# A change to a kernel

A Trainium2 kernel in raw Bass. Each change is traced through the code before it is run; then its result is given, and at the end why.

## The inputs

From the reference program:

~~~python
kernel_name = 'mk_seq_postln_d1_jaxref_r8_13f5da'
~~~

The reference program's inputs, by name, type and shape:

~~~text
L0_attn_hidden_states: float32 [2, 512, 512]
L0_attn_w_in: float32 [1284, 512]
L0_attn_conv_w: float32 [768, 4]
L0_attn_conv_b: float32 [768]
L0_attn_A_log: float32 [4]
L0_attn_D: float32 [4]
L0_attn_dt_bias: float32 [4]
L0_attn_w_out: float32 [512, 512]
L0_attn_ln1_w: float32 [512]
L0_attn_ln2_w: float32 [512]
L0_attn_gate_w: float32 [1792, 512]
L0_attn_up_w: float32 [1792, 512]
L0_attn_down_w: float32 [512, 1792]
L0_ffn_w_gate: float32 [8, 170, 64]
L0_ffn_w_up: float32 [8, 170, 64]
L0_ffn_w_down: float32 [8, 64, 170]
~~~

## The kernel

This version passes the check below. Parts that the changes do not touch are left out, as marked.

~~~python
from contextlib import ExitStack
import numpy as np
import concourse.bass as bass
from concourse import mybir
F32 = mybir.dt.float32
F32R = mybir.dt.float32r
BF16 = mybir.dt.bfloat16
ALU = mybir.AluOpType
ACT = mybir.ActivationFunctionType
P = 128
BATCH, SEQ, D = 2, 512, 512
TOK = BATCH * SEQ
TILES = TOK // P
CPB = SEQ // P
KT = D // P
HEADS = 4
CONV = 6
TAPS = 4
# ... lines 19 to 24 stand in the diff
OR = P // OCT
OM = -(-OH // OR)
OHP = OM * OR
OCT_N = OCT * OH * OD
IN_BLOCKS = 5
STREAM = IN_BLOCKS + NJ + NJ // 2
SERIES = 7
# ... lines 32 to 52 left out
def build(nc, x_rows, params, w_stream, w_out, oct_raw, out):
    sign = octonion_signs()
    with ExitStack() as ctx:
        def sem(name):
            return ctx.enter_context(nc.semaphore(name))
        def sb(name, shape, dt=F32, scope=ctx):
            return scope.enter_context(nc.sbuf_tensor(name, shape, dt))
        xr = sb("xr", [P, TILES, D])
        AH = sb("AH", [P, KT, TOK], F32R)
        AL = sb("AL", [P, KT, TOK], F32R)
        ident = sb("ident", [P, P])
# ... lines 64 to 66 left out
        veps = sb("veps", [P, 2, 1])
        bn = sb("bn", [P, 2, 6])
        mv = sb("mv", [P, 2, 2])
        rln = sb("rln", [P, 2, 1])
        oscale = sb("oscale", [P, 3])
        oth = sb("oth", [P, 2, 3])
        asum = sb("asum", [P, 3])
        gbuf = sb("gbuf", [P, 2, SEQ])
        late = ExitStack()
        wraw = sb("wraw", [P, 2, 2 * D], F32, late)
        WH = sb("WH", [P, 2, 2 * D], F32R, late)
        WL = sb("WL", [P, 2, 2 * D], F32R, late)
        mix = ExitStack()
        ZT = sb("ZT", [P, KT, TOK], F32, mix)
        XBC = sb("XBC", [P, CONV, TOK], F32, mix)
        par = sb("par", [P, C_END], F32, mix)
# ... lines 83 to 89 stand in the diff
        wdtL = sb("wdtL", [P, KT, HEADS], F32R, mix)
        U = sb("U", [P, P], F32, mix)
        ones = sb("ones", [P, P], F32, mix)
        strict = sb("strict", [P, P], F32, mix)
        onesR = sb("onesR", [P, P], F32R, mix)
        strictR = sb("strictR", [P, P], F32R, mix)
        identB = sb("identB", [P, P], BF16, mix)
        nmask = sb("nmask", [P, P], BF16, mix)
        v = sb("v", [P, TILES, HEADS], F32, mix)
        sp_e = sb("sp_e", [P, TILES, HEADS], F32, mix)
        sp_s = sb("sp_s", [P, TILES, HEADS], F32, mix)
        sp_2 = sb("sp_2", [P, TILES, HEADS], F32, mix)
        sp_p = sb("sp_p", [P, TILES, HEADS], F32, mix)
        dt = sb("dt", [P, TILES, HEADS], F32, mix)
        a = sb("a", [P, TILES, HEADS], F32, mix)
# ... lines 105 to 129 stand in the diff
        mlp.close()
        late.close()
        FH = sb("FH", [P, OM, TOK], F32R)
        FL = sb("FL", [P, OM, TOK], F32R)
        GU = sb("GU", [P, 2, KT, OCT * OHP], F32R)
        DN = sb("DN", [P, OCT, OM, OD], F32R)
        ps = [ctx.enter_context(nc.psum_tensor(f"ps{n}", [P, D], F32)) for n in range(8)]
# ... lines 137 to 140 left out
        w_in = [sem(f"w_in{n}") for n in range(2)]
        wo_in = sem("wo_in")
        oct_in = sem("oct_in")
        table_out = sem("table_out")
        gu_in, dn_in = sem("gu_in"), sem("dn_in")
        y_out = sem("y_out")
        zeroed, masks = sem("zeroed"), sem("masks")
        masks_r = sem("masks_r")
        w_hi, w_lo = sem("w_hi"), sem("w_lo")
        wo_hi, wo_lo = sem("wo_hi"), sem("wo_lo")
        sq1, r1, xn1, tr1, hi1, lo1 = (sem(n) for n in ("sq1", "r1", "xn1", "tr1", "hi1", "lo1"))
        sq2, r2, xn2, tr2, hi2, lo2 = (sem(n) for n in ("sq2", "r2", "xn2", "tr2", "hi2", "lo2"))
        wdt_hi, wdt_lo = sem("wdt_hi"), sem("wdt_lo")
# ... lines 154 to 161 stand in the diff
        gate_ps, up_ps, gate_act, unit = sem("gate_ps"), sem("up_ps"), sem("gate_act"), sem("unit")
        h_hi, h_lo, down_used = sem("h_hi"), sem("h_lo"), sem("down_used")
        acc_ps, res2, ln = sem("acc_ps"), sem("res2"), sem("ln")
        x_new, tr3, hi3, lo3 = sem("x_new"), sem("tr3"), sem("hi3"), sem("lo3")
        fgate_ps, fup_ps, fgate_act, funit, f_hi, f_lo = (
            sem(n) for n in ("fgate_ps", "fup_ps", "fgate_act", "funit", "f_hi", "f_lo"))
        eps_added = [sem("eps_added1"), sem("eps_added2")]
        var_ready, rln_ready = [sem("var3"), sem("var4")], [sem("rln3"), sem("rln4")]
        facc_ps, y_rows = sem("facc_ps"), sem("y_rows")
        cw = par[:, C_CW:C_CB].rearrange("p (c k) -> p c k", k=TAPS)
        ln_row = [par[:, C_LN1:C_LN1 + D], par[:, C_LN2:C_LN2 + D]]
        def f(ap):
            return ap.bitcast(F32)
        def tile(n):
            return slice(n * P, (n + 1) * P)
        def half(n):
            return slice(n * SEQ, (n + 1) * SEQ)
        def heads(ap):
            return ap.unsqueeze(2).broadcast_to([P, HEADS, P])
        def over_heads(ap):
            return ap.unsqueeze(1).broadcast_to([P, HEADS, P])
        IN_UNITS = IN_BLOCKS * 4
        CONV_UNITS = CONV * 2
        def in_unit(u):
            return u // 4, (u // 2) % 2, u % 2
        def n_states(c):
            return sum(1 for e in range(c) if e % CPB < CPB - 1)
        def n_carried(c):
            return sum(1 for e in range(c) if e % CPB)
        SP_ALL = 12 + SERIES
# ... lines 192 to 199 stand in the diff
            return (IN_BLOCKS + e) // 2 + 1
        def wait_w_used(eng, n):
            if n < 0:
                return
            if n < IN_BLOCKS:
                eng.wait_ge(proj, 4 * (n + 1))
            elif n < IN_BLOCKS + NJ:
                eng.wait_ge(up_ps, 2 * (n - IN_BLOCKS + 1))
            else:
                eng.wait_ge(down_used, n - IN_BLOCKS - NJ + 1)
        def hi_of(act, i, ready, done, bank):
            act.wait_ge(ready, i + 1)
            act.activation(AH[:, :, tile(i)], bank[:, :].rearrange("p (t q) -> p t q", t=KT), ACT.Copy
                           ).then_inc(done, 1)
        def lo_of(dve, i, hi, done, bank):
            dve.wait_ge(hi, i + 1)
            dve.tensor_tensor(AL[:, :, tile(i)], bank[:, :].rearrange("p (t q) -> p t q", t=KT),
                              f(AH[:, :, tile(i)]), ALU.subtract).then_inc(done, 1)
        block = ctx.enter_context(nc.Block())
        @block.sync
        def _(sync):
# ... lines 221 to 233 left out
            sync.dma_start(oraw[:, :, :], oct_raw.rearrange("m p n -> p m n")).then_inc(oct_in, 16)
            for n in range(2, IN_BLOCKS):
                load_w(n)
            for e in range(2):
                n = IN_BLOCKS + e
# ... lines 239 to 245 stand in the diff
                sync.dma_start(dn_table[s], t[:, 2, :]).then_inc(table_out, 16)
            for n in range(IN_BLOCKS, IN_BLOCKS + 2):
                sync.wait_ge(wo_lo, n - IN_BLOCKS + 1)
                sync.dma_start(wraw[:, n % 2, :], w_stream[n]
                               ).then_inc(w_in[n % 2], 16)
            sync.wait_ge(lo2, TILES)
# ... lines 252 to 270 left out
        def _(pool):
# ... lines 272 to 288 left out
            def split_w(n):
                pool.wait_ge(w_hi, n + 1)
                pool.tensor_tensor(WL[:, n % 2, :], wraw[:, n % 2, :], f(WH[:, n % 2, :]), ALU.subtract
                                   ).then_inc(w_lo, 1)
            def rstd_of(which, i, sq, r):
                pool.wait_ge(sq, i + 1)
                pool.tensor_tensor(rstd[:, which, i:i + 1], sumsq[:, which, i:i + 1], half_pow[:, 1:2], ALU.add
                                   ).then_inc(eps_added[which], 1)
                pool.wait_ge(eps_added[which], i + 1)
                pool.tensor_tensor(rstd[:, which, i:i + 1], rstd[:, which, i:i + 1], half_pow[:, 0:1], ALU.pow
                                   ).then_inc(r, 1)
            def rln_of(i, ve, re):
                pool.wait_ge(ve, i + 1)
                pool.tensor_tensor(rln[:, i % 2, :], veps[:, i % 2, :], half_pow[:, 0:1], ALU.pow).then_inc(re, 1)
            for i in range(TILES):
# ... lines 304 to 356 stand in the diff
                split_w(n)
            for i in range(TILES):
                rln_of(i, var_ready[0], rln_ready[0])
            for n in range(2 * OM):
                hf, m = divmod(n, OM)
# ... lines 362 to 367 left out
        def _(act):
            def w_hi_of(n):
                act.wait_ge(w_in[n % 2], 16 * w_loads(n))
                wait_w_used(act, n - 2)
                act.activation(WH[:, n % 2, :], wraw[:, n % 2, :], ACT.Copy).then_inc(w_hi, 1)
# ... lines 373 to 393 left out
            def conv_silu(u):
                b, hf, g = in_unit(u)
                act.wait_ge(tap, (TAPS - 1) * (u + 1))
                act.activation(XBC[:, 2 * b + g, half(hf)], pre[:, u % 2, :], ACT.Silu).then_inc(conv_act, 1)
            for u in range(CONV_UNITS):
                if u == 4:
# ... lines 400 to 451 stand in the diff
                if i:
                    act.wait_ge(sq2, i)
                else:
                    act.wait_ge(sq1, TILES)
# ... lines 456 to 481 stand in the diff
            for j in range(1, NJ):
                w_hi_of(IN_BLOCKS + j + 1)
                gate(2 * j, 2 * j)
                gate(2 * j + 1, 2 * j + 1)
# ... lines 486 to 512 left out
        def _(pe):
            def three(out_ap, sH, sL, mH, mL, start, stop):
                pe.matmul(out_ap, sH, mH, start=start, stop=False)
                pe.matmul(out_ap, sH, mL, start=False, stop=False)
                return pe.matmul(out_ap, sL, mH, start=False, stop=stop)
# ... lines 518 to 526 left out
            def in_proj(u):
                b, hf, g = in_unit(u)
                if u % 4 == 0:
                    pe.wait_ge(w_lo, b + 1)
                if b == 0:
                    pe.wait_ge(lo1, CPB * (hf + 1))
                if u >= 6:
                    if u - 6 < CONV_UNITS:
                        pe.wait_ge(tap, (TAPS - 1) * (u - 5))
                    else:
                        pe.wait_ge(z_act, u - 5 - CONV_UNITS)
                for t in range(KT):
                    w = slice((g * KT + t) * P, (g * KT + t + 1) * P)
                    mm = three(ps[u % 6][:, :], WH[:, b % 2, w], WL[:, b % 2, w],
                               AH[:, t, half(hf)], AL[:, t, half(hf)], t == 0, t == KT - 1)
                mm.then_inc(proj, 1)
# ... lines 543 to 547 left out
            turn1(5)
            in_proj(1)
            turn1(6)
            turn1(7)
# ... lines 552 to 589 stand in the diff
                pe.wait_ge(att, c + 1)
# ... lines 591 to 611 stand in the diff
                if i:
# ... lines 613 to 618 stand in the diff
                mm.then_inc(o_ps, 1)
            def turn2(i):
# ... lines 621 to 642 stand in the diff
                        mm = three(ps[2 * pair + g][:, :], WH[:, slot, w], WL[:, slot, w],
                                   AH[:, t, half(hf)], AL[:, t, half(hf)], t == 0, t == KT - 1)
                    mm.then_inc(done, 1)
            for j in range(NJ):
# ... lines 647 to 677 stand in the diff
                turn3(i)
            for n in range(2 * OM):
                hf, m = divmod(n, OM)
                if n == 0:
                    pe.wait_ge(gu_in, 16 * OCT * OCT)
                    pe.wait_ge(lo3, CPB)
# ... lines 684 to 712 left out
        def _(dve):
            def scaled_rows(i, rows, which, r, made):
                dve.wait_ge(r, i + 1)
                if which == 0 and i >= 2:
                    dve.wait_ge(tr1, i - 1)
                if which == 1 and i >= 2:
                    dve.wait_ge(tr2, i - 1)
                dve.scalar_tensor_tensor(out=xn[:, i % 2, :], in0=rows, scalar=rstd[:, which, i:i + 1],
                                         in1=ln_row[which], op0=ALU.mult, op1=ALU.mult).then_inc(made, 1)
# ... lines 722 to 734 left out
            def conv_taps(u):
                b, hf, g = in_unit(u)
                dve.wait_ge(conv0, u + 1)
                for k in range(1, TAPS):
# ... lines 739 to 741 left out
                    dve.scalar_tensor_tensor(out=o, in0=ps[u % 6][:, 0:SEQ - k],
                                             scalar=cw[:, 2 * b + g, TAPS - 1 - k:TAPS - k], in1=o,
                                             op0=ALU.mult, op1=ALU.add).then_inc(tap, 1)
            done = [0]
            def step(ins):
                done[0] += 1
                ins.then_inc(sp, 1)
# ... lines 749 to 755 stand in the diff
                                              op0=ALU.mult, op1=ALU.min))
            def softplus_rest():
                dve.wait_ge(sp_exp, 2)
                step(dve.tensor_scalar(sp_2[:, :, :], sp_e[:, :, :], 2.0, None, ALU.add))
# ... lines 760 to 771 left out
                step(dve.scalar_tensor_tensor(out=a[:, :, :], in0=dt[:, :, :], scalar=-1.0,
                                              in1=negA[:, :].unsqueeze(1).broadcast_to([P, TILES, HEADS]),
                                              op0=ALU.mult, op1=ALU.mult))
                step(dve.tensor_copy(aH[:, :, :], a[:, :, :]))
                step(dve.tensor_tensor(aL[:, :, :], a[:, :, :], f(aH[:, :, :]), ALU.subtract))
# ... lines 777 to 783 stand in the diff
            dve.wait_ge(abs_ps, 1)
            dve.tensor_scalar(oscale[:, :], ps[7][:, 0:3], 1.0 / OCT_N, None, ALU.mult).then_inc(tern, 1)
            dve.wait_ge(tern, 1)
            dve.tensor_scalar(oth[:, 0, :], oscale[:, :], 0.5, None, ALU.mult).then_inc(th, 1)
            dve.tensor_scalar(oth[:, 1, :], oscale[:, :], -0.5, None, ALU.mult).then_inc(th, 1)
            dve.wait_ge(th, 2)
            for n in range(3):
                dve.tensor_scalar(tpos[:, n, :], oraw[:, n, :], oth[:, 0, n:n + 1], None, ALU.is_gt
# ... lines 792 to 815 stand in the diff
                dve.wait_ge(s_ps, n_states(c) + 1)
                if c % CPB == 0:
                    if c:
                        dve.wait_ge(y_ps, c)
                    dve.tensor_copy(S[:, :, :].rearrange("p h q -> p (h q)"), ps[5][:, :]).then_inc(s_new, 1)
                    return
# ... lines 822 to 843 stand in the diff
                    dve.wait_ge(sq2, i - 1)
                    dve.wait_ge(xn2, i - 1)
                    dve.wait_ge(res1, i - 1)
                dve.tensor_tensor(hrow[:, i % 2, :], ps[6][:, :], xr[:, i, :], ALU.add).then_inc(h_rows, 1)
# ... lines 848 to 871 stand in the diff
            lo_of(dve, TILES - 1, hi2, lo2, ps[7])
            for n in range(1, 2 * NJ):
                mlp_unit(n, n)
            for j in range(NJ):
                dve.wait_ge(h_hi, j + 1)
                dve.tensor_tensor(AL[:, j % 4, :], hraw[:, j, :], f(AH[:, j % 4, :]), ALU.subtract
                                  ).then_inc(h_lo, 1)
            links = [0]
            def link(ins):
# ... lines 881 to 902 stand in the diff
                dve.wait_ge(fup_ps, n + 1)
                dve.scalar_tensor_tensor(out=gbuf[:, n % 2, :], in0=ps[2 * (n % 2) + 1][:, :],
                                         scalar=oscale[:, 1:2], in1=gbuf[:, n % 2, :],
                                         op0=ALU.mult, op1=ALU.mult).then_inc(funit, 1)
            for i in range(TILES):
# ... lines 908 to 914 stand in the diff
    import numpy as np
    import concourse.bacc as bacc
    from concourse.bass_utils import run_bass_kernel_spmd as run
    c = np.ascontiguousarray
    x = c(L0_attn_hidden_states).reshape(TOK, D)
    w_in, gate_w, up_w, down_w, w_out = (np.asarray(w) for w in (
# ... lines 921 to 925 left out
    order = [(D, D + P), (D + 2 * P, D + 3 * P), (D + 4 * P, D + 5 * P), (0, P), (2 * P, 3 * P)]
    blocks = [pair(group(w_in, m), group(w_in, n)) for m, n in order]
    blocks += [pair(group(gate_w, j * P), group(up_w, j * P)) for j in range(NJ)]
    down = down_w.T.reshape(NJ // 2, 2, P, D).transpose(0, 2, 1, 3).reshape(NJ // 2, P, 2 * D)
# ... lines 930 to 959 left out
~~~

## The check

Each version is built for the chip and then run in the instruction-level simulator with its race detector on. The run must end, and the outputs must be finite and agree with the reference within bounds. A version can fail by a data race, a semaphore race, a deadlock, NaN or inf, wrong values, a read of memory that it has not written, or a refusal by the build. The simulator fills memory that was never written with NaN and refuses most reads of bytes that still belong to an earlier tile.

## Change 1, to the kernel above

~~~diff
--- before.py
+++ after.py
@@ -19,6 +19,7 @@
 INTER = 1792
 NJ = INTER // P
 EPS = 1e-5
+CARRIED = TILES - BATCH
 OCT = 8
 OD = D // OCT
 OH = 170
@@ -83,7 +84,6 @@
         WOH = sb("WOH", [P, KT, D], F32R, mix)
         WOL = sb("WOL", [P, KT, D], F32R, mix)
         xn = sb("xn", [P, 2, D], F32, mix)
-        hrow = sb("hrow", [P, 2, D], F32, mix)
         pre = sb("pre", [P, 2, SEQ], F32, mix)
         junk = sb("junk", [P, D], F32, mix)
         wdtH = sb("wdtH", [P, KT, HEADS], F32R, mix)
@@ -105,25 +105,24 @@
         aH = sb("aH", [P, TILES, HEADS], F32R, mix)
         aL = sb("aL", [P, TILES, HEADS], F32R, mix)
         negA = sb("negA", [P, HEADS], F32, mix)
-        ssd = ExitStack()
-        RH = sb("RH", [P, 2, HEADS, P], F32R, ssd)
-        RL = sb("RL", [P, 2, HEADS, P], F32R, ssd)
-        LT = sb("LT", [P, HEADS, P], F32, ssd)
-        EC = sb("EC", [P, HEADS, P], F32, ssd)
-        CE = sb("CE", [P, HEADS, P], F32, ssd)
-        XW = sb("XW", [P, HEADS, P], F32, ssd)
-        AT = sb("AT", [P, HEADS, P], F32, ssd)
-        XBr = sb("XBr", [P, 2, P], F32, ssd)
-        S = sb("S", [P, HEADS, P], F32, ssd)
-        wend = sb("wend", [P, HEADS], F32, ssd)
-        yt = sb("yt", [P, HEADS, P], F32, ssd)
-        yg = sb("yg", [P, HEADS, P], F32, ssd)
-        ssd.close()
+        wend = sb("wend", [P, TILES, HEADS], F32, mix)
+        gdec = sb("gdec", [P, CARRIED, HEADS], F32, mix)
+        RH = sb("RH", [P, 2, HEADS, P], F32R, mix)
+        RL = sb("RL", [P, 2, HEADS, P], F32R, mix)
+        first = ExitStack()
+        dtT = sb("dtT", [HEADS, TOK], F32, first)
+        first.close()
+        LT = sb("LT", [P, TILES, HEADS, P], F32, mix)
+        EC = sb("EC", [P, CARRIED, HEADS, P], F32, mix)
         ter = ExitStack()
         oraw = sb("oraw", [P, 3, OHP * 4], F32, ter)
         tpos = sb("tpos", [P, 3, OHP * 4], F32, ter)
-        tneg = sb("tneg", [P, 3, OHP * 4], F32, ter)
         ter.close()
+        hrow = sb("hrow", [P, 2, D], F32, mix)
+        XW = sb("XW", [P, 2, HEADS, P], F32, mix)
+        XBr = sb("XBr", [P, 2, 2, P], F32, mix)
+        S = sb("S", [P, HEADS, P], F32, mix)
+        yg = sb("yg", [P, 2, HEADS, P], F32, mix)
         mix.close()
         mlp = ExitStack()
         hraw = sb("hraw", [P, NJ, TOK], F32, mlp)
@@ -154,8 +153,9 @@
         proj, conv0, tap, conv_act, z_act = (sem(n) for n in ("proj", "conv0", "tap", "conv_act", "z_act"))
         dt_ps, sp_exp, sp = sem("dt_ps"), sem("sp_exp"), sem("sp")
         abs_sum, abs_ps, tern, th = sem("abs_sum"), sem("abs_ps"), sem("tern"), sem("th")
-        r_made, decay_ps, xb_ps, cb_ps = sem("r_made"), sem("decay_ps"), sem("xb_ps"), sem("cb_ps")
-        decay_exp, xb_rows, att, w_end = sem("decay_exp"), sem("xb_rows"), sem("att"), sem("w_end")
+        dtT_ps, dtT_in = sem("dtT_ps"), sem("dtT_in")
+        r_made, lt_ps, ec_ps, xb_ps, cb_ps = (sem(n) for n in ("r_made", "lt_ps", "ec_ps", "xb_ps", "cb_ps"))
+        lt_exp, ec_exp, xb_rows, att, ends = (sem(n) for n in ("lt_exp", "ec_exp", "xb_rows", "att", "ends"))
         ce_made, xw_made, y_ps, s_ps, s_new = (sem(n) for n in ("ce_made", "xw_made", "y_ps", "s_ps", "s_new"))
         y_skip, y_gate, y_hi, y_lo = sem("y_skip"), sem("y_gate"), sem("y_hi"), sem("y_lo")
         o_ps, h_rows, res1 = sem("o_ps"), sem("h_rows"), sem("res1")
@@ -192,8 +192,6 @@
         def residual(pool, c):
             pool.wait_ge(h_rows, c + 1)
             pool.tensor_tensor(xr[:, c, :], xr[:, c, :], hrow[:, c % 2, :], ALU.add).then_inc(res1, 1)
-        def absj():
-            return pre[:, :, :].rearrange("p a q -> p (a q)")[:, 0:OHP * 4]
         def w_loads(n):
             return n // 2 + 1 + (1 if n >= IN_BLOCKS else 0)
         def wo_loads(e):
@@ -239,7 +237,7 @@
                 sync.wait_ge(w_lo, n - 1)
                 sync.dma_start(wraw[:, n % 2, :], w_out[e]).then_inc(w_in[n % 2], 16)
             sync.wait_ge(tern, 3)
-            for s, t in enumerate((tpos, tneg)):
+            for s, t in enumerate((tpos, oraw)):
                 for g in range(2):
                     sync.dma_start(gu_table[s, :, :, g, :], t[:, g, :].rearrange("p (j o) -> p j o", j=4)
                                    ).then_inc(table_out, 16)
@@ -304,53 +302,57 @@
                 rstd_of(0, i, sq1, r1)
                 if i == 2:
                     split_w(0)
-            for n in range(1, IN_BLOCKS):
-                split_w(n)
+            split_w(1)
+            def r_of(c):
+                if c >= 2:
+                    pool.wait_ge(lt_ps, c - 1)
+                    pool.wait_ge(ec_ps, max(1, n_carried(c - 1)))
+                pool.tensor_tensor(RH[:, c % 2], over_heads(U[:, :]), heads(f(aH[:, c, :])), ALU.mult
+                                   ).then_inc(r_made, 1)
+                pool.tensor_tensor(RL[:, c % 2], over_heads(U[:, :]), heads(f(aL[:, c, :])), ALU.mult
+                                   ).then_inc(r_made, 1)
+            def state_inputs(c):
+                if c % CPB:
+                    n = n_carried(c)
+                    pool.tensor_tensor(EC[:, n], XBC[:, 2:CONV, tile(c)], EC[:, n], ALU.mult
+                                       ).then_inc(ce_made, 1)
+                if c % CPB < CPB - 1:
+                    pool.wait_ge(xb_rows, c + 1)
+                    if c >= 2:
+                        pool.wait_ge(s_ps, n_states(c - 1))
+                    pool.tensor_tensor(XW[:, c % 2], over_heads(XBr[:, c % 2, 0, :]), heads(wend[:, c, :]),
+                                       ALU.mult).then_inc(xw_made, 1)
+            pool.wait_ge(sp, SP_ALL)
+            pool.wait_ge(masks, 5)
+            for c in range(2):
+                r_of(c)
+            split_w(2)
+            split_w(3)
+            for c in range(2, CPB):
+                r_of(c)
+            split_w(4)
+            for c in range(CPB, TILES):
+                r_of(c)
             for e in range(2):
                 pool.wait_ge(wo_hi, e + 1)
                 pool.tensor_tensor(WOL[:, 2 * e:2 * e + 2, :].rearrange("p t n -> p (t n)"),
                                    wraw[:, (IN_BLOCKS + e) % 2, :],
                                    f(WOH[:, 2 * e:2 * e + 2, :].rearrange("p t n -> p (t n)")), ALU.subtract
                                    ).then_inc(wo_lo, 1)
-            def r_of(c):
-                if c >= 2:
-                    pool.wait_ge(decay_ps, c - 1)
-                pool.tensor_tensor(RH[:, c % 2], over_heads(U[:, :]), heads(f(aH[:, c, :])), ALU.mult
-                                   ).then_inc(r_made, 1)
-                pool.tensor_tensor(RL[:, c % 2], over_heads(U[:, :]), heads(f(aL[:, c, :])), ALU.mult
-                                   ).then_inc(r_made, 1)
-            def state_inputs(c):
-                pool.wait_ge(decay_exp, 2 * (c + 1))
-                if c % CPB:
-                    if c > 1:
-                        pool.wait_ge(y_ps, c)
-                    pool.tensor_tensor(CE[:, :, :], XBC[:, 2:CONV, tile(c)], EC[:, :, :], ALU.mult
-                                       ).then_inc(ce_made, 1)
-                if c % CPB < CPB - 1:
-                    pool.wait_ge(w_end, c + 1)
-                    pool.wait_ge(xb_rows, c + 1)
-                    if n_states(c):
-                        pool.wait_ge(s_ps, n_states(c))
-                    pool.tensor_tensor(XW[:, :, :], over_heads(XBr[:, 0, :]), heads(wend[:, :]), ALU.mult
-                                       ).then_inc(xw_made, 1)
-            pool.wait_ge(sp, SP_ALL)
-            pool.wait_ge(masks, 5)
+            pool.wait_ge(ends, 2)
             pool.wait_ge(table_out, 96)
-            r_of(0)
-            for c in range(TILES):
-                if c + 1 < TILES:
-                    r_of(c + 1)
-                state_inputs(c)
-                pool.wait_ge(y_hi, c + 1)
-                pool.tensor_tensor(AL[:, :, tile(c)], yg[:, :, :], f(AH[:, :, tile(c)]), ALU.subtract
+            state_inputs(0)
+            for k in range(TILES):
+                if k + 1 < TILES:
+                    state_inputs(k + 1)
+                pool.wait_ge(y_hi, k + 1)
+                pool.tensor_tensor(AL[:, :, tile(k)], yg[:, k % 2], f(AH[:, :, tile(k)]), ALU.subtract
                                    ).then_inc(y_lo, 1)
-                if c >= 1:
-                    rstd_of(1, c - 1, sq2, r2)
-                if c == 1 or c == 2:
-                    split_w(IN_BLOCKS + c - 1)
-                if c >= 2:
-                    residual(pool, c - 2)
-            residual(pool, TILES - 2)
+                if k >= 1:
+                    rstd_of(1, k - 1, sq2, r2)
+                    residual(pool, k - 1)
+                if k in (2, 3):
+                    split_w(IN_BLOCKS + k - 2)
             rstd_of(1, TILES - 1, sq2, r2)
             residual(pool, TILES - 1)
             for n in range(IN_BLOCKS + 2, STREAM):
@@ -400,52 +402,55 @@
                     w_hi_of(2)
                 if u == 8:
                     w_hi_of(3)
+                if u == 3:
+                    for hf in range(BATCH):
+                        act.wait_ge(dtT_ps, hf + 1)
+                        act.activation(dtT[:, half(hf)], ps[6 + hf][0:HEADS, :], ACT.Copy).then_inc(dtT_in, 1)
                 if u == 6:
                     act.wait_ge(sp, 2)
                     act.activation(sp_e[:, :, :], sp_s[:, :, :], ACT.Exp).then_inc(sp_exp, 1)
                     act.activation(negA[:, :], par[:, C_ALOG:C_ALOG + HEADS], ACT.Exp).then_inc(sp_exp, 1)
+                if u == 9:
+                    act.wait_ge(oct_in, 16)
+                    for n in range(3):
+                        if n:
+                            act.wait_ge(abs_sum, n)
+                        act.activation(tpos[:, 0, :], oraw[:, n, :], ACT.Abs,
+                                       accum_out=asum[:, n:n + 1]).then_inc(abs_sum, 1)
                 conv_first(u)
                 if u >= 1:
                     conv_silu(u - 1)
             conv_silu(CONV_UNITS - 1)
-            w_hi_of(4)
-            for u in range(CONV_UNITS, IN_UNITS):
+            def decays(c):
+                act.wait_ge(lt_ps, c + 1)
+                act.activation(LT[:, c].rearrange("p h q -> p (h q)"), ps[6][:, :], ACT.Exp).then_inc(lt_exp, 1)
+                if c % CPB:
+                    n = n_carried(c)
+                    act.wait_ge(ec_ps, n + 1)
+                    act.activation(EC[:, n].rearrange("p h q -> p (h q)"), ps[7][:, :], ACT.Exp
+                                   ).then_inc(ec_exp, 1)
+            def z_silu(u):
                 b, hf, g = in_unit(u)
                 act.wait_ge(proj, u + 1)
                 act.activation(ZT[:, 2 * (b - 3) + g, half(hf)], ps[u % 6][:, :], ACT.Silu).then_inc(z_act, 1)
-                if u == CONV_UNITS:
-                    act.wait_ge(oct_in, 16)
-                    act.wait_ge(conv_act, CONV_UNITS)
-                    for n in range(3):
-                        if n:
-                            act.wait_ge(abs_sum, n)
-                        act.activation(absj(), oraw[:, n, :], ACT.Abs,
-                                       accum_out=asum[:, n:n + 1]).then_inc(abs_sum, 1)
-                if u in (14, 17):
-                    e = (u - 14) // 3
-                    act.wait_ge(w_in[(IN_BLOCKS + e) % 2], 16 * wo_loads(e))
-                    act.activation(WOH[:, 2 * e:2 * e + 2, :].rearrange("p t n -> p (t n)"),
-                                   wraw[:, (IN_BLOCKS + e) % 2, :], ACT.Copy).then_inc(wo_hi, 1)
-            def decays(c):
-                act.wait_ge(decay_ps, c + 1)
-                if c >= 1:
-                    act.wait_ge(att, c)
-                    act.wait_ge(w_end, c)
-                    if n_states(c):
-                        act.wait_ge(s_new, n_states(c))
-                    if n_carried(c):
-                        act.wait_ge(ce_made, n_carried(c))
-                act.activation(LT[:, :, :].rearrange("p h q -> p (h q)"), ps[0][:, :], ACT.Exp
-                               ).then_inc(decay_exp, 1)
-                act.activation(EC[:, :, :].rearrange("p h q -> p (h q)"), ps[1][:, :], ACT.Exp
-                               ).then_inc(decay_exp, 1)
+            act.wait_ge(sp, 1)
+            for b in range(BATCH):
+                for c in range(CPB * b, CPB * (b + 1)):
+                    decays(c)
+                if b == 0:
+                    w_hi_of(4)
+                for u in range(CONV_UNITS + CPB * b, CONV_UNITS + CPB * (b + 1)):
+                    z_silu(u)
+                e = b
+                act.wait_ge(w_in[(IN_BLOCKS + e) % 2], 16 * wo_loads(e))
+                act.activation(WOH[:, 2 * e:2 * e + 2, :].rearrange("p t n -> p (t n)"),
+                               wraw[:, (IN_BLOCKS + e) % 2, :], ACT.Copy).then_inc(wo_hi, 1)
             def rows_xb(c):
                 act.wait_ge(xb_ps, c + 1)
-                if c >= 1:
-                    act.wait_ge(y_ps, c)
-                    if n_states(c):
-                        act.wait_ge(s_ps, n_states(c))
-                act.activation(XBr[:, :, :].rearrange("p a q -> p (a q)"), ps[2][:, 0:2 * P], ACT.Copy
+                if c >= 2:
+                    act.wait_ge(y_ps, c - 1)
+                    act.wait_ge(s_ps, n_states(c - 1))
+                act.activation(XBr[:, c % 2].rearrange("p a q -> p (a q)"), ps[2][:, 0:2 * P], ACT.Copy
                                ).then_inc(xb_rows, 1)
             def norm2(i):
                 act.wait_ge(h_rows, i + 1)
@@ -456,26 +461,28 @@
                 act.activation(junk[:, :], hrow[:, i % 2, :], ACT.Square, scale=float(D) ** -0.5,
                                accum_out=sumsq[:, 1, i:i + 1]).then_inc(sq2, 1)
             act.wait_ge(table_out, 96)
-            for c in range(TILES):
-                decays(c)
-                rows_xb(c)
-                if c >= 2:
-                    hi_of(act, c - 2, tr2, hi2, ps[7])
-                if c >= 1:
-                    norm2(c - 1)
-                act.wait_ge(y_gate, c + 1)
-                if c == 0:
+            rows_xb(0)
+            for k in range(TILES):
+                if k >= 3:
+                    hi_of(act, k - 3, tr2, hi2, ps[7])
+                if k + 1 < TILES:
+                    rows_xb(k + 1)
+                act.wait_ge(y_gate, k + 1)
+                if k == 0:
                     act.wait_ge(proj, IN_UNITS)
-                act.activation(AH[:, :, tile(c)], yg[:, :, :], ACT.Copy).then_inc(y_hi, 1)
-                if c in (0, 1):
-                    w_hi_of(IN_BLOCKS + c)
+                act.activation(AH[:, :, tile(k)], yg[:, k % 2], ACT.Copy).then_inc(y_hi, 1)
+                if k >= 1:
+                    norm2(k - 1)
+                if k in (1, 2):
+                    w_hi_of(IN_BLOCKS + k - 1)
+            hi_of(act, TILES - 3, tr2, hi2, ps[7])
+            norm2(TILES - 1)
             hi_of(act, TILES - 2, tr2, hi2, ps[7])
-            norm2(TILES - 1)
             def gate(n, slot):
                 act.wait_ge(gate_ps, n + 1)
                 if not isinstance(n, int) or n >= 2:
                     act.wait_ge(unit, n - 1)
-                act.activation(gbuf[:, slot % 2, :], ps[2 * (slot % 3)][:, :], ACT.Silu).then_inc(gate_act, 1)
+                act.activation(gbuf[:, slot % 2, :], ps[2 * (slot % 4)][:, :], ACT.Silu).then_inc(gate_act, 1)
             gate(0, 0)
             hi_of(act, TILES - 1, tr2, hi2, ps[7])
             gate(1, 1)
@@ -552,38 +559,50 @@
             for u in range(2, 4):
                 in_proj(u)
             pe.wait_ge(wdt_lo, 1)
-            for i in range(TILES):
+            for hf in range(BATCH):
                 for t in range(KT):
-                    mm = three(ps[7][:, HEADS * i:HEADS * (i + 1)], AH[:, t, tile(i)], AL[:, t, tile(i)],
-                               wdtH[:, t, :], wdtL[:, t, :], t == 0, t == KT - 1)
+                    mm = three(ps[6 + hf][0:HEADS, :], wdtH[:, t, :], wdtL[:, t, :],
+                               AH[:, t, half(hf)], AL[:, t, half(hf)], t == 0, t == KT - 1)
+                mm.then_inc(dtT_ps, 1)
+            in_proj(4)
+            pe.wait_ge(dtT_in, BATCH)
+            for i in range(TILES):
+                mm = pe.transpose(ps[6][:, HEADS * i:HEADS * (i + 1)], dtT[:, tile(i)],
+                                  ident[0:HEADS, 0:HEADS])
             mm.then_inc(dt_ps, 1)
-            for u in range(4, IN_UNITS):
-                in_proj(u)
-                if u == CONV_UNITS + 3:
-                    pe.wait_ge(abs_sum, 3)
-                    pe.wait_ge(sp, 1)
-                    pe.matmul(ps[7][:, 0:3], ones[:, :], asum[:, :], start=True, stop=True).then_inc(abs_ps, 1)
-            def front(c):
+            def exponents(c):
                 pe.wait_ge(r_made, 2 * (c + 1))
                 if c:
-                    pe.wait_ge(decay_exp, 2 * c)
+                    pe.wait_ge(lt_exp, c)
+                    if n_carried(c):
+                        pe.wait_ge(ec_exp, n_carried(c))
                 else:
                     pe.wait_ge(masks_r, 2)
-                    pe.wait_ge(z_act, IN_UNITS - CONV_UNITS)
+                    pe.wait_ge(tern, 1)
                 rH = RH[:, c % 2, :, :].rearrange("p h q -> p (h q)")
                 rL = RL[:, c % 2, :, :].rearrange("p h q -> p (h q)")
-                pe.matmul(ps[0][:, :], strictR[:, :], rH, start=True, stop=False)
-                pe.matmul(ps[0][:, :], strictR[:, :], rL, start=False, stop=False)
-                pe.matmul(ps[0][:, :].rearrange("p (h q) -> p h q", h=HEADS), identB[:, :],
-                          over_heads(nmask[:, :]), start=False, stop=True)
-                pe.matmul(ps[1][:, :], onesR[:, :], rH, start=True, stop=False)
-                pe.matmul(ps[1][:, :], onesR[:, :], rL, start=False, stop=True).then_inc(decay_ps, 1)
+                pe.matmul(ps[6][:, :], strictR[:, :], rH, start=True, stop=False)
+                pe.matmul(ps[6][:, :], strictR[:, :], rL, start=False, stop=False)
+                pe.matmul(ps[6][:, :].rearrange("p (h q) -> p h q", h=HEADS), identB[:, :],
+                          over_heads(nmask[:, :]), start=False, stop=True).then_inc(lt_ps, 1)
+                if c % CPB:
+                    pe.matmul(ps[7][:, :], onesR[:, :], rH, start=True, stop=False)
+                    pe.matmul(ps[7][:, :], onesR[:, :], rL, start=False, stop=True).then_inc(ec_ps, 1)
+            for u in range(5, IN_UNITS):
+                in_proj(u)
+                if u == CONV_UNITS - 1:
+                    pe.wait_ge(abs_sum, 3)
+                    pe.matmul(ps[7][:, 0:3], ones[:, :], asum[:, :], start=True, stop=True).then_inc(abs_ps, 1)
+                if u >= CONV_UNITS:
+                    exponents(u - CONV_UNITS)
+            def front(c):
                 if c:
                     pe.wait_ge(xb_rows, c)
+                    pe.wait_ge(att, c)
+                else:
+                    pe.wait_ge(z_act, 4)
                 pe.transpose(ps[2][:, 0:P], XBC[:, 0, tile(c)], ident[:, :])
                 pe.transpose(ps[2][:, P:2 * P], XBC[:, 1, tile(c)], ident[:, :]).then_inc(xb_ps, 1)
-                if c:
-                    pe.wait_ge(att, c)
                 pe.matmul(ps[3][:, :].rearrange("p (h q) -> p h q", h=HEADS), XBC[:, 1, tile(c)],
                           XBC[:, 2:CONV, tile(c)], start=True, stop=True).then_inc(cb_ps, 1)
             def back(c):
@@ -591,21 +610,24 @@
                 pe.wait_ge(xb_rows, c + 1)
                 if c:
                     pe.wait_ge(y_skip, c)
+                else:
+                    pe.wait_ge(z_act, IN_UNITS - CONV_UNITS)
                 carried = c % CPB > 0
-                mm = pe.matmul(ps[4][:, :], XBr[:, 0, :], AT[:, :, :].rearrange("p h q -> p (h q)"),
+                mm = pe.matmul(ps[4][:, :], XBr[:, c % 2, 0, :], LT[:, c].rearrange("p h q -> p (h q)"),
                                start=True, stop=not carried, skip_group_check=True)
                 if carried:
-                    pe.wait_ge(ce_made, n_carried(c) + 1)
+                    n = n_carried(c)
+                    pe.wait_ge(ce_made, n + 1)
                     pe.wait_ge(s_new, n_states(c))
                     for h in range(HEADS):
-                        mm = pe.matmul(ps[4][:, tile(h)], S[:, h, :], CE[:, h, :], start=False,
+                        mm = pe.matmul(ps[4][:, tile(h)], S[:, h, :], EC[:, n, h, :], start=False,
                                        stop=h == HEADS - 1, skip_group_check=True)
                 mm.then_inc(y_ps, 1)
                 if c % CPB < CPB - 1:
                     pe.wait_ge(xw_made, n_states(c) + 1)
                     if n_states(c):
                         pe.wait_ge(s_new, n_states(c))
-                    pe.matmul(ps[5][:, :], XBr[:, 1, :], XW[:, :, :].rearrange("p h q -> p (h q)"),
+                    pe.matmul(ps[5][:, :], XBr[:, c % 2, 1, :], XW[:, c % 2].rearrange("p h q -> p (h q)"),
                               start=True, stop=True).then_inc(s_ps, 1)
             def out_proj(i):
                 pe.wait_ge(y_lo, i + 1)
@@ -613,6 +635,7 @@
                     pe.wait_ge(h_rows, i)
                 else:
                     pe.wait_ge(wo_lo, 2)
+                    pe.wait_ge(lt_exp, TILES)
                 for t in range(KT):
                     mm = three(ps[6][:, :], AH[:, t, tile(i)], AL[:, t, tile(i)],
                                WOH[:, t, :], WOL[:, t, :], t == 0, t == KT - 1)
@@ -621,22 +644,22 @@
                 if i:
                     pe.wait_ge(lo2, i)
                 else:
-                    pe.wait_ge(tern, 1)
+                    pe.wait_ge(ec_exp, CARRIED)
                 turn(i, xn[:, i % 2, :], xn2, tr2, ps[7])
             front(0)
-            for c in range(TILES):
-                if c + 1 < TILES:
-                    front(c + 1)
-                if c >= 1:
-                    out_proj(c - 1)
-                back(c)
-                if c >= 2:
-                    turn2(c - 2)
+            for k in range(TILES):
+                if k + 1 < TILES:
+                    front(k + 1)
+                back(k)
+                if k >= 1:
+                    out_proj(k - 1)
+                if k >= 2:
+                    turn2(k - 2)
             out_proj(TILES - 1)
             turn2(TILES - 2)
             def gate_up(n, hf, slot, pair):
-                if n >= 3:
-                    pe.wait_ge(unit, n - 2)
+                if n >= 4:
+                    pe.wait_ge(unit, n - 3)
                 for g, done in enumerate((gate_ps, up_ps)):
                     for t in range(KT):
                         w = slice((g * KT + t) * P, (g * KT + t + 1) * P)
@@ -647,31 +670,31 @@
                 pe.wait_ge(w_lo, IN_BLOCKS + j + 1)
                 if j == 0:
                     pe.wait_ge(lo2, CPB)
-                gate_up(2 * j, 0, (IN_BLOCKS + j) % 2, (2 * j) % 3)
+                gate_up(2 * j, 0, (IN_BLOCKS + j) % 2, (2 * j) % 4)
                 if j == 0:
                     turn2(TILES - 1)
                     pe.wait_ge(lo2, TILES)
-                gate_up(2 * j + 1, 1, (IN_BLOCKS + j) % 2, (2 * j + 1) % 3)
+                gate_up(2 * j + 1, 1, (IN_BLOCKS + j) % 2, (2 * j + 1) % 4)
             pe.wait_ge(unit, 2 * NJ)
-            for jj in range(NJ // 2):
-                slot = (IN_BLOCKS + NJ + jj) % 2
+            def down(jj, e, i):
+                slot, j = (IN_BLOCKS + NJ + jj) % 2, 2 * jj + e
+                return three(ps[i][:, :], AH[:, j % 4, tile(i)], AL[:, j % 4, tile(i)],
+                             WH[:, slot, e * D:(e + 1) * D], WL[:, slot, e * D:(e + 1) * D],
+                             j == 0, j == NJ - 1)
+            for jj in range(NJ // 2 - 2):
                 pe.wait_ge(w_lo, IN_BLOCKS + NJ + jj + 1)
-                last = jj == NJ // 2 - 1
-                order = ([(e, i) for i in range(TILES) for e in range(2)] if last
-                         else [(e, i) for e in range(2) for i in range(TILES)])
-                if last:
-                    pe.wait_ge(h_lo, NJ)
-                for e, i in order:
-                    j = 2 * jj + e
-                    if not last and i == 0:
-                        pe.wait_ge(h_lo, j + 1)
-                    mm = three(ps[i][:, :], AH[:, j % 4, tile(i)], AL[:, j % 4, tile(i)],
-                               WH[:, slot, e * D:(e + 1) * D], WL[:, slot, e * D:(e + 1) * D],
-                               j == 0, j == NJ - 1)
-                    if last and e == 1:
-                        mm.then_inc(acc_ps, 1)
-                if not last:
-                    mm.then_inc(down_used, 1)
+                for e in range(2):
+                    pe.wait_ge(h_lo, 2 * jj + e + 1)
+                    for i in range(TILES):
+                        mm = down(jj, e, i)
+                mm.then_inc(down_used, 1)
+            pe.wait_ge(w_lo, STREAM)
+            pe.wait_ge(h_lo, NJ)
+            for i in range(TILES):
+                for jj in (NJ // 2 - 2, NJ // 2 - 1):
+                    for e in range(2):
+                        mm = down(jj, e, i)
+                mm.then_inc(acc_ps, 1)
             def turn3(i):
                 turn(i, xr[:, i, :], x_new, tr3, ps[i])
             for i in range(CPB):
@@ -749,7 +772,7 @@
                 dve.wait_ge(sp, done[0])
             def softplus_first():
                 dve.wait_ge(dt_ps, 1)
-                step(dve.tensor_tensor(v[:, :, :], ps[7][:, 0:TILES * HEADS].rearrange("p (c h) -> p c h", h=HEADS),
+                step(dve.tensor_tensor(v[:, :, :], ps[6][:, 0:TILES * HEADS].rearrange("p (c h) -> p c h", h=HEADS),
                                        par[:, C_DTB:C_DTB + HEADS].unsqueeze(1).broadcast_to([P, TILES, HEADS]),
                                        ALU.add))
                 step(dve.scalar_tensor_tensor(out=sp_s[:, :, :], in0=v[:, :, :], scalar=-1.0, in1=v[:, :, :],
@@ -777,7 +800,7 @@
                 assert done[0] == SP_ALL, done
             for u in range(CONV_UNITS):
                 conv_taps(u)
-                if u == 4:
+                if u == 3:
                     softplus_first()
                 if u == 7:
                     softplus_rest()
@@ -792,24 +815,24 @@
                                   ).then_inc(th, 1)
             dve.wait_ge(th, 5)
             for n in range(3):
-                dve.scalar_tensor_tensor(out=tneg[:, n, :], in0=oraw[:, n, :], scalar=oth[:, 1, n:n + 1],
+                dve.scalar_tensor_tensor(out=oraw[:, n, :], in0=oraw[:, n, :], scalar=oth[:, 1, n:n + 1],
                                          in1=tpos[:, n, :], op0=ALU.is_lt, op1=ALU.subtract).then_inc(th, 1)
             dve.wait_ge(th, 8)
-            dve.tensor_scalar(tpos[:, 0:2, :], tneg[:, 0:2, :], -1.0, None, ALU.mult).then_inc(tern, 1)
-            dve.tensor_scalar(tpos[:, 2, :], tneg[:, 2, :], -1.0, None, ALU.mult).then_inc(tern, 1)
+            dve.tensor_scalar(tpos[:, 0:2, :], oraw[:, 0:2, :], -1.0, None, ALU.mult).then_inc(tern, 1)
+            dve.tensor_scalar(tpos[:, 2, :], oraw[:, 2, :], -1.0, None, ALU.mult).then_inc(tern, 1)
+            dve.wait_ge(lt_exp, TILES)
+            dve.tensor_tensor(wend[:, :, :], dt[:, :, :], LT[:, :, :, P - 1], ALU.mult).then_inc(ends, 1)
+            dve.wait_ge(ec_exp, CARRIED)
+            dve.tensor_copy(gdec[:, :, :], EC[:, :, :, P - 1]).then_inc(ends, 1)
             def attention(c):
-                dve.wait_ge(decay_exp, 2 * (c + 1))
                 dve.wait_ge(cb_ps, c + 1)
-                if c:
-                    dve.wait_ge(y_ps, c)
+                if c == 0:
+                    dve.wait_ge(ends, 2)
                 for h in range(HEADS):
-                    ins = dve.scalar_tensor_tensor(out=AT[:, h, :], in0=ps[3][:, tile(h)],
-                                                   scalar=dt[:, c, h:h + 1], in1=LT[:, h, :],
+                    ins = dve.scalar_tensor_tensor(out=LT[:, c, h, :], in0=ps[3][:, tile(h)],
+                                                   scalar=dt[:, c, h:h + 1], in1=LT[:, c, h, :],
                                                    op0=ALU.mult, op1=ALU.mult)
                 ins.then_inc(att, 1)
-                if n_states(c):
-                    dve.wait_ge(xw_made, n_states(c))
-                dve.tensor_tensor(wend[:, :], dt[:, c, :], LT[:, :, P - 1], ALU.mult).then_inc(w_end, 1)
             def state(c):
                 if c % CPB == CPB - 1:
                     return
@@ -822,22 +845,21 @@
                 dve.wait_ge(y_ps, c + 1)
                 dve.wait_ge(s_new, n_states(c))
                 for h in range(HEADS):
-                    ins = dve.scalar_tensor_tensor(out=S[:, h, :], in0=S[:, h, :], scalar=EC[:, h, P - 1:P],
+                    ins = dve.scalar_tensor_tensor(out=S[:, h, :], in0=S[:, h, :],
+                                                   scalar=gdec[:, n_carried(c), h:h + 1],
                                                    in1=ps[5][:, tile(h)], op0=ALU.mult, op1=ALU.add)
                 ins.then_inc(s_new, 1)
             def y_of(c):
                 dve.wait_ge(y_ps, c + 1)
-                if c:
-                    dve.wait_ge(y_gate, c)
+                if c >= 2:
+                    dve.wait_ge(y_lo, c - 1)
                 for h in range(HEADS):
-                    ins = dve.scalar_tensor_tensor(out=yt[:, h, :], in0=XBC[:, 0, tile(c)],
+                    ins = dve.scalar_tensor_tensor(out=yg[:, c % 2, h, :], in0=XBC[:, 0, tile(c)],
                                                    scalar=par[:, C_D + h:C_D + h + 1],
                                                    in1=ps[4][:, tile(h)], op0=ALU.mult, op1=ALU.add)
                 ins.then_inc(y_skip, 1)
                 dve.wait_ge(y_skip, c + 1)
-                if c:
-                    dve.wait_ge(y_lo, c)
-                dve.tensor_tensor(yg[:, :, :], yt[:, :, :], ZT[:, :, tile(c)], ALU.mult).then_inc(y_gate, 1)
+                dve.tensor_tensor(yg[:, c % 2], yg[:, c % 2], ZT[:, :, tile(c)], ALU.mult).then_inc(y_gate, 1)
             def h_of(i):
                 dve.wait_ge(o_ps, i + 1)
                 if i >= 2:
@@ -848,24 +870,30 @@
             dve.wait_ge(table_out, 96)
             dve.wait_ge(conv_act, CONV_UNITS)
             dve.wait_ge(z_act, IN_UNITS - CONV_UNITS)
-            for c in range(TILES):
-                attention(c)
-                if c >= 1:
-                    h_of(c - 1)
-                if c >= 2:
-                    lo_of(dve, c - 2, hi2, lo2, ps[7])
-                y_of(c)
-                state(c)
-                if c >= 1:
-                    scaled_rows(c - 1, hrow[:, (c - 1) % 2, :], 1, r2, xn2)
+            def norm2(i):
+                scaled_rows(i, hrow[:, i % 2, :], 1, r2, xn2)
+            attention(0)
+            for k in range(TILES):
+                if k + 1 < TILES:
+                    attention(k + 1)
+                if k >= 3:
+                    lo_of(dve, k - 3, hi2, lo2, ps[7])
+                if k >= 2:
+                    norm2(k - 2)
+                y_of(k)
+                state(k)
+                if k >= 1:
+                    h_of(k - 1)
+            lo_of(dve, TILES - 3, hi2, lo2, ps[7])
+            norm2(TILES - 2)
             h_of(TILES - 1)
             lo_of(dve, TILES - 2, hi2, lo2, ps[7])
-            scaled_rows(TILES - 1, hrow[:, (TILES - 1) % 2, :], 1, r2, xn2)
+            norm2(TILES - 1)
             def mlp_unit(n, slot):
                 j, hf = divmod(n, 2)
                 dve.wait_ge(gate_act, n + 1)
                 dve.wait_ge(up_ps, n + 1)
-                dve.tensor_tensor(hraw[:, j, half(hf)], gbuf[:, slot % 2, :], ps[2 * (slot % 3) + 1][:, :],
+                dve.tensor_tensor(hraw[:, j, half(hf)], gbuf[:, slot % 2, :], ps[2 * (slot % 4) + 1][:, :],
                                   ALU.mult).then_inc(unit, 1)
             dve.wait_ge(res1, TILES)
             mlp_unit(0, 0)
@@ -881,22 +909,25 @@
                 links[0] += 1
                 ins.then_inc(ln, 1)
                 dve.wait_ge(ln, links[0])
-            def layernorm(i, done):
+            def moments(i, which):
                 link(dve.bn_stats(bn[:, i % 2, :], xr[:, i, :]))
                 link(dve.bn_aggr(mv[:, i % 2, :], bn[:, i % 2, :]))
-                ve, re = var_ready[done is y_rows], rln_ready[done is y_rows]
-                if i >= 2:
-                    dve.wait_ge(re, i - 1)
-                dve.tensor_scalar(veps[:, i % 2, :], mv[:, i % 2, 1:2], EPS, None, ALU.add).then_inc(ve, 1)
-                dve.wait_ge(re, i + 1)
+                dve.tensor_scalar(veps[:, i % 2, :], mv[:, i % 2, 1:2], EPS, None, ALU.add
+                                  ).then_inc(var_ready[which], 1)
+            def normalize(i, which, done):
+                dve.wait_ge(rln_ready[which], i + 1)
                 dve.tensor_scalar(xr[:, i, :], xr[:, i, :], mv[:, i % 2, 0:1], rln[:, i % 2, 0:1],
                                   ALU.subtract, ALU.mult).then_inc(done, 1)
             for i in range(TILES):
                 dve.wait_ge(acc_ps, i + 1)
                 link(dve.tensor_tensor(xr[:, i, :], xr[:, i, :], ps[i][:, :], ALU.add))
-                layernorm(i, x_new)
-                if i:
-                    lo_of(dve, i - 1, hi3, lo3, ps[i - 1])
+                moments(i, 0)
+                if i >= 1:
+                    normalize(i - 1, 0, x_new)
+                if i >= 2:
+                    lo_of(dve, i - 2, hi3, lo3, ps[i - 2])
+            normalize(TILES - 1, 0, x_new)
+            lo_of(dve, TILES - 2, hi3, lo3, ps[TILES - 2])
             lo_of(dve, TILES - 1, hi3, lo3, ps[TILES - 1])
             for n in range(2 * OM):
                 dve.wait_ge(fgate_act, n + 1)
@@ -908,7 +939,8 @@
                 dve.wait_ge(facc_ps, i + 1)
                 link(dve.scalar_tensor_tensor(out=xr[:, i, :], in0=ps[4 + i % 4][:, :], scalar=oscale[:, 2:3],
                                               in1=xr[:, i, :], op0=ALU.mult, op1=ALU.add))
-                layernorm(i, y_rows)
+                moments(i, 1)
+                normalize(i, 1, y_rows)
 def kernel(L0_attn_hidden_states, L0_attn_w_in, L0_attn_conv_w, L0_attn_conv_b, L0_attn_A_log, L0_attn_D,
            L0_attn_dt_bias, L0_attn_w_out, L0_attn_ln1_w, L0_attn_ln2_w, L0_attn_gate_w, L0_attn_up_w,
            L0_attn_down_w, L0_ffn_w_gate, L0_ffn_w_up, L0_ffn_w_down):
~~~

### Trace

1. Hunks in order.
- `CARRIED` = 6.
- SBUF: hrow moves. CE, AT, yt and tneg go. `wend`, `gdec`, `LT` (8 chunks) and `EC` (6) become resident. `dtT` underlies LT. `oraw`/`tpos` underlie hrow, XW, XBr, S, yg.
- Semaphores: dtT_ps, dtT_in, lt_ps, ec_ps, lt_exp, ec_exp, ends.
- `absj` goes; Abs scratch is `tpos[:, 0, :]`. The sync table loop reads oraw.
- Pool: new r_of/split_w order, state_inputs ping-pong, new main loop.
- ACT: dtT copy, Abs at u == 9, decays mixed with z_silu, new loop, gate banks mod 4.
- PE: transposed dt projection, `exponents` on ps[6]/ps[7], front/back/out_proj order, `down` regrouped.
- DVE: softplus at u == 3, in-place oraw, wend/gdec, in-place LT, yg pairs, moments/normalize.

2. Space, bytes per partition. Outside `late`: xr, AH, AL 49152, ident 512, gbuf 4096, small ones about 264: 54024. `late`: 24576. `mix` up to RL: ZT+XBC 40960, par about 4264 (its layout is not printed), WOH+WOL 16384, xn+pre+junk 10240, wdt pair 128, five masks 2560, two bf16 masks 512, nine dt-size tiles 1152, negA+wend+gdec 240, RH+RL 8192: 84632. LT 16384, EC 12288. OHP = 11·16 = 176, so oraw and tpos are 8448 each, 16896, above the 16384 of hrow..yg. Total 54024+24576+130200 = 208800, against about 212992 usable (208 KiB in the Trainium skill's SBUF page). About 4 KiB remain in this phase, with padding inside it; the later phase of FH, FL, GU and DN, 157696 over the same 54024, is tighter, but unchanged from the passing version. It fits.

3. dt path. PE writes `ps[6 + hf][0:HEADS, :]`; in_proj(2) had waited lo1 ≥ 8, so turn1's bank readers are finished. ACT at u == 3 waits dtT_ps and copies. PE waits `dtT_in, BATCH`, then transposes [4,128] with `ident[0:HEADS, 0:HEADS]` to [128,4] at columns 4i, the layout softplus_first reads from ps[6]. Operands are SBUF in, PSUM out, K = 4 on both. in_proj(4) sits between and needs w_lo 2, which is `split_w(1)`, placed before Pool's SP wait. No circle.

4. Does LT[0:2] overwrite live dtT? decays(0) follows `act.wait_ge(sp, 1)`; sp 1 is the DVE add that waited dt_ps, so the transposes are done. Closed.

5. Abs: tpos has no earlier user, oraw waits oct_in, and the three passes chain on abs_sum. PE waits abs_sum 3 after in_proj(11), while ACT reaches u == 9 needing only tap 24. ps[7] was read last by the dtT copy, already waited.

6. Can Pool's new order deadlock? SP_ALL needs softplus_rest at u == 7, which needs proj 8 and no w_lo 3. Then r_of(0), r_of(1), split_w(2), split_w(3) (w_hi_of(3) at ACT u == 8, proj 8). r_of(2) waits lt_ps 1 and ec_ps max(1, 0) = 1, given by exponents(1) after in_proj(13). That needs r_made 4 (present), lt_exp 1, and tern 1 from DVE after abs_ps. r_of(3) waits lt 2, ec 1. split_w(4) needs w_hi 5: ACT issues it after decays(0..3), which need exponents(3) after in_proj(15). in_proj(16) needs w_lo 5. Good.
exponents(5) needs lt_exp 5. ACT reaches decays(4) after z_silu(12..15) and the e = 0 copy; wo_loads(0) = 3 matches loads 1, 3 and W_out on slot 1. in_proj(18), (19) need z_act 1, 2, already given. r_of(7) waits lt 6, ec n_carried(6) = 4. The circle never forms.

7. Banks at exponents: ps[6] was read by DVE (sp 1) and ps[7] by the oscale instruction; `pe.wait_ge(tern, 1)` covers both. Later trips wait lt_exp c and ec_exp n_carried(c). RH reuse: r_of(6) waits lt_ps 5, chunk 4 having no ec matmul.

8. Ternary: `oraw = (oraw < -th) - tpos`, then tpos = -oraw after th 8 = 2+3+3. Element for element in place, the old tneg values. Table DMAs start at tern 3 and total 6·16 = 96. Who overwrites that memory? DVE, ACT and Pool each wait table_out 96 before hrow/S/yg, XBr and XW.

9. `wend` takes LT's last column after lt_exp 8; `gdec` takes EC's after ec_exp 6. Pool's in-place EC product waits ends 2, and attention(0)'s in-place LT write too. XBC reaches Pool ordered, since lt_exp follows conv_silu on ACT. gdec index at c = 5 is n_carried = 3, where decays put it.

10. Ping-pong. XW at c = 2 waits s_ps n_states(1) = 1; c = 4 waits 3; c = 6 waits n_states(5) = 4: each covers c-2. rows_xb(c) waits y_ps c-1 and the same s_ps, and XBr's Pool reader finished before that s_ps. yg: y_of(c) waits y_lo c-1, so Pool has finished c-2, and y_lo follows y_hi.
front(0) waits z_act 4, freeing ps[2], ps[3] (units 14, 15); back(0) waits z_act 8 for ps[4], ps[5] (16, 17).

11. Main loop. k = 0: attention(1) needs cb_ps 2 from front(1), which needs xb_rows 1 and att 1. k = 1: h_of(0) needs o_ps 1, out_proj(0) needs y_lo 1. k = 4: turn2(2) needs xn2 3, from r2 3 at Pool k = 3, sq2 3 at ACT k = 3, h_rows 3 at DVE k = 3; lo2 2 comes from DVE k = 4, whose hi2 2 needs turn2(1) at PE k = 3. h_of(3) needs res1 2. Tail: lo(5) needs tr2 6 (PE k = 7); h_of(7) needs o_ps 8, sq2 6, xn2 6, res1 6; turn2(6) needs lo2 6, xn2 7; hi(6) follows norm2(7). All arrive.
Weight copies: slot 1 load count for n = 5 is 4 (1, 3, W_out, 5); slot 0 for n = 6 is 5.

12. Is GU/DN, which now covers LT..yg, loaded too early? Sync waits `lo2, TILES`. The last lo_of follows DVE's `res1, TILES`, so Pool's last hrow read is finished, and y_ps, y_lo are older. Any further waits there are left out, but this one suffices.

13. Gate banks: pair 3 is ps[6], ps[7]; gate_up(3) follows `lo2, TILES`, after h_of(7) and the final lo. `unit, n - 3` frees pair n mod 4. ACT and DVE use the same modulus.

14. Down: down_used reaches 5 now. w_hi_of(25) waits for n = 23, so 5; w_hi_of(24) waits 4. AH slot j = 13 replaces j = 9 (jj = 4), freed at 5; ACT's exact wait is left out. STREAM = 26 blocks are split. Each ps[i] gets j = 10..13 once and start only at j = 0.

15. Layernorm: the wait before veps is gone. veps(i) comes after normalize(i-2), which waited rln_ready ≥ i-1, so Pool's read of that slot is over. rln_of(i) waits var_ready i+1, issued after normalize(i-2) with linked completions between. mv[i%2] is likewise rewritten only behind normalize(i-2) and a completed link. x_new and lo3 alternate as before, so turn3's chain is unchanged.

16. No fault survives. The riskiest new accesses are LT over dtT, closed by `act.wait_ge(sp, 1)`, and Pool's in-place EC product against gdec, closed by `pool.wait_ge(ends, 2)`. Residual risk is the tight SBUF total and a left-out wait. The forecast is a pass.

Verdict before the run: it passes the check (chance of passing: 87 in 100).

### Result

The version passed the check.

## Why change 1 passed

A near version deadlocked:

~~~text
DeadlockException: Deadlock detected!
simulate(): machine quiescent with 14 timeline(s) still parked — deadlock:
  Core 0: PL waits for PE, PE waits for PL.
  Core 0: PL is stuck at I-332 (EventSemaphore, just before kernel.py:310): lt_ps (Sem149) is 0 and must be >= 1. PE I-1401 (Matmult, kernel.py:588) would add 1, but comes 16 instructions after I-1383, where PE is stuck; 7 more instructions would add to it.
  Core 0: PE is stuck at I-1383 (EventSemaphore, just before kernel.py:524): w_lo (Sem117) is 3 and must be >= 4. PL I-340 (TensorTensor, kernel.py:2
~~~

From that version to this one:

~~~diff
--- before.py
+++ after.py
@@ -328,11 +328,9 @@
                 r_of(c)
             split_w(2)
+            split_w(3)
             for c in range(2, CPB):
                 r_of(c)
-            split_w(3)
-            for c in range(CPB, CPB + 2):
-                r_of(c)
             split_w(4)
-            for c in range(CPB + 2, TILES):
+            for c in range(CPB, TILES):
                 r_of(c)
             for e in range(2):
~~~

The place that could most easily break is Pool's order between the decay inputs and the weight splits. PE runs `exponents(u - CONV_UNITS)` only after `in_proj(u)`, so exponents(0) comes after in_proj(12). Since 12 // 4 = 3 and 12 % 4 = 0, in_proj(12) first waits `pe.wait_ge(w_lo, b + 1)`, that is w_lo 4, which the fourth split, `split_w(3)`, supplies. On Pool, r_of(2) waits `pool.wait_ge(lt_ps, c - 1)`, lt_ps 1, which exponents(0) supplies. So `split_w(3)` must precede r_of(2), and in this version it stands directly before `for c in range(2, CPB)`.

The near version had `split_w(3)` after that loop. Its message matches: Pool is stuck with lt_ps 0 needing 1, PE with w_lo 3 needing 4. The 7 further instructions that would add to lt_ps fit exponents(1) to exponents(7).

The next split is safe the other way round. r_of(3) needs lt_ps 2 and ec_ps 1, both given by exponents(1) after in_proj(13). Then `split_w(4)` provides w_lo 5 before in_proj(16), and r_of(4) onward follow it. The rule is that each in-order queue must issue what the other's next wait needs. It follows from the code, and the message shows the circle.

On a chip. No chip run of this version is shown, and a pass in the simulator leaves that open.

The trace in hindsight. Step 6 decided it. It walked Pool's real order and put split_w(3) ahead of r_of(2), but never named the wait that makes this place matter: in_proj(12) needs w_lo 4. It recounted only in_proj(16) with w_lo 5. Step 16 ranked LT over dtT and the EC product as riskiest, not this queue order. The pass settles the tight SBUF total of step 2, where the parameter layout and small tiles were left out. It also settles, for the simulator, step 12's unseen sync waits and step 14's unseen ACT wait on AH slots.

To carry over. When one engine's work is interleaved into another's stream, find for every wait on the new semaphore the older waits ahead of its producer (here w_lo 4 before exponents(0)), and check that whatever the waiting engine itself must issue to satisfy them is issued before the new wait.
